# Ordering of the last step's tile-1 scratch write on the Activation queue against the earlier pair reads

A Trainium2 kernel in raw Bass, reviewed for correctness before it was run.

## The reference

~~~python
import numpy as np
import jax
import jax.numpy as jnp
def _softmax(x, axis=-1):
    return jax.nn.softmax(x, axis=axis)
def _gelu(x):
    return jax.nn.gelu(x, approximate=True)
def _silu(x):
    return jax.nn.silu(x)
def _sigmoid(x):
    return jax.nn.sigmoid(x)
def _layernorm(x, axis=-1, eps=1e-05):
    m = jnp.mean(x, axis=axis, keepdims=True)
    v = jnp.var(x, axis=axis, keepdims=True)
    return (x - m) / jnp.sqrt(v + eps)
def _scatter_add(tgt, idx, src, axis=0):
    return tgt.at[idx].add(src)
def _segment_sum(src, seg, n):
    return jax.ops.segment_sum(src, seg, n)
kernel_name = 'mk_dlrm_tower_d1_rec_r8_8edde9'
def setup_inputs(seed: int=0):
    np.random.seed(seed)
    _w = jnp.asarray
    def _rec_inputs():
        import jax
        import jax.numpy as jnp
        _tk = jax.random.key(seed)
        ids = jnp.stack([jax.random.randint(jax.random.fold_in(_tk, 200 + f), (2048,), 0, v, jnp.int32) for f, v in enumerate([1250, 125000, 12500, 1000, 1000, 12500, 1250, 12500, 12500, 1000, 1250, 1000, 1250, 1250, 12500, 12500, 1250, 1000, 1000, 1000, 1000, 12500, 1000, 1250, 1000, 1250, 1250])], axis=1)
        tbl_0 = 0.05 * jax.random.normal(jax.random.fold_in(_tk, 500 + 0), (1250, 128), jnp.float32)
        tbl_1 = 0.05 * jax.random.normal(jax.random.fold_in(_tk, 500 + 1), (125000, 128), jnp.float32)
        tbl_2 = 0.05 * jax.random.normal(jax.random.fold_in(_tk, 500 + 2), (12500, 128), jnp.float32)
        tbl_3 = 0.05 * jax.random.normal(jax.random.fold_in(_tk, 500 + 3), (1000, 128), jnp.float32)
        tbl_4 = 0.05 * jax.random.normal(jax.random.fold_in(_tk, 500 + 4), (1000, 128), jnp.float32)
        tbl_5 = 0.05 * jax.random.normal(jax.random.fold_in(_tk, 500 + 5), (12500, 128), jnp.float32)
        tbl_6 = 0.05 * jax.random.normal(jax.random.fold_in(_tk, 500 + 6), (1250, 128), jnp.float32)
        tbl_7 = 0.05 * jax.random.normal(jax.random.fold_in(_tk, 500 + 7), (12500, 128), jnp.float32)
        tbl_8 = 0.05 * jax.random.normal(jax.random.fold_in(_tk, 500 + 8), (12500, 128), jnp.float32)
        tbl_9 = 0.05 * jax.random.normal(jax.random.fold_in(_tk, 500 + 9), (1000, 128), jnp.float32)
        tbl_10 = 0.05 * jax.random.normal(jax.random.fold_in(_tk, 500 + 10), (1250, 128), jnp.float32)
        tbl_11 = 0.05 * jax.random.normal(jax.random.fold_in(_tk, 500 + 11), (1000, 128), jnp.float32)
        tbl_12 = 0.05 * jax.random.normal(jax.random.fold_in(_tk, 500 + 12), (1250, 128), jnp.float32)
        tbl_13 = 0.05 * jax.random.normal(jax.random.fold_in(_tk, 500 + 13), (1250, 128), jnp.float32)
        tbl_14 = 0.05 * jax.random.normal(jax.random.fold_in(_tk, 500 + 14), (12500, 128), jnp.float32)
        tbl_15 = 0.05 * jax.random.normal(jax.random.fold_in(_tk, 500 + 15), (12500, 128), jnp.float32)
        tbl_16 = 0.05 * jax.random.normal(jax.random.fold_in(_tk, 500 + 16), (1250, 128), jnp.float32)
        tbl_17 = 0.05 * jax.random.normal(jax.random.fold_in(_tk, 500 + 17), (1000, 128), jnp.float32)
        tbl_18 = 0.05 * jax.random.normal(jax.random.fold_in(_tk, 500 + 18), (1000, 128), jnp.float32)
        tbl_19 = 0.05 * jax.random.normal(jax.random.fold_in(_tk, 500 + 19), (1000, 128), jnp.float32)
        tbl_20 = 0.05 * jax.random.normal(jax.random.fold_in(_tk, 500 + 20), (1000, 128), jnp.float32)
        tbl_21 = 0.05 * jax.random.normal(jax.random.fold_in(_tk, 500 + 21), (12500, 128), jnp.float32)
        tbl_22 = 0.05 * jax.random.normal(jax.random.fold_in(_tk, 500 + 22), (1000, 128), jnp.float32)
        tbl_23 = 0.05 * jax.random.normal(jax.random.fold_in(_tk, 500 + 23), (1250, 128), jnp.float32)
        tbl_24 = 0.05 * jax.random.normal(jax.random.fold_in(_tk, 500 + 24), (1000, 128), jnp.float32)
        tbl_25 = 0.05 * jax.random.normal(jax.random.fold_in(_tk, 500 + 25), (1250, 128), jnp.float32)
        tbl_26 = 0.05 * jax.random.normal(jax.random.fold_in(_tk, 500 + 26), (1250, 128), jnp.float32)
        _rk = jax.random.fold_in(_tk, 7)
        r_bottom_mlp_out = 4.13588e-05 + 0.999923 * jax.random.normal(jax.random.fold_in(_rk, 101), (2048, 128), jnp.float32)
        W_top1 = 0.0405887 * jax.random.normal(jax.random.fold_in(_tk, 801), (607, 512), jnp.float32)
        W_top2 = 0.0441942 * jax.random.normal(jax.random.fold_in(_tk, 802), (512, 256), jnp.float32)
        W_top3 = 0.0625 * jax.random.normal(jax.random.fold_in(_tk, 803), (256, 1), jnp.float32)
        b_top1 = jnp.zeros((512,), jnp.float32)
        b_top2 = jnp.zeros((256,), jnp.float32)
        return (r_bottom_mlp_out, ids, tbl_0, tbl_1, tbl_2, tbl_3, tbl_4, tbl_5, tbl_6, tbl_7, tbl_8, tbl_9, tbl_10, tbl_11, tbl_12, tbl_13, tbl_14, tbl_15, tbl_16, tbl_17, tbl_18, tbl_19, tbl_20, tbl_21, tbl_22, tbl_23, tbl_24, tbl_25, tbl_26, W_top1, b_top1, W_top2, b_top2, W_top3)
    r_bottom_mlp_out, ids, tbl_0, tbl_1, tbl_2, tbl_3, tbl_4, tbl_5, tbl_6, tbl_7, tbl_8, tbl_9, tbl_10, tbl_11, tbl_12, tbl_13, tbl_14, tbl_15, tbl_16, tbl_17, tbl_18, tbl_19, tbl_20, tbl_21, tbl_22, tbl_23, tbl_24, tbl_25, tbl_26, W_top1, b_top1, W_top2, b_top2, W_top3 = _rec_inputs()
    def _L0_rec_setup():
        import jax, jax.numpy as jnp
        import numpy as np
        NUM_FEATURES = 27
        def _tril_indices(F):
            idx = []
            for i in range(F):
                for j in range(i):
                    idx.append(i * F + j)
            return np.asarray(idx, dtype=np.int32)
        TRIL_IDX = _tril_indices(NUM_FEATURES)
        key = jax.random.key(seed)
        k1, k2 = jax.random.split(key)
        B, F, D = (8192, NUM_FEATURES, 128)
        features = jax.random.normal(k1, (B, F, D), dtype=jnp.float32)
        bottom_mlp_out = jax.random.normal(k2, (B, D), dtype=jnp.float32)
        return {'features': features, 'bottom_mlp_out': bottom_mlp_out}
    _L0_rec_all = _L0_rec_setup()
    _L0_rec_in = {k: v for k, v in _L0_rec_all.items() if k in ()}
    del _L0_rec_all
    return {'r_bottom_mlp_out': r_bottom_mlp_out, 'ids': ids, 'tbl_0': tbl_0, 'tbl_1': tbl_1, 'tbl_2': tbl_2, 'tbl_3': tbl_3, 'tbl_4': tbl_4, 'tbl_5': tbl_5, 'tbl_6': tbl_6, 'tbl_7': tbl_7, 'tbl_8': tbl_8, 'tbl_9': tbl_9, 'tbl_10': tbl_10, 'tbl_11': tbl_11, 'tbl_12': tbl_12, 'tbl_13': tbl_13, 'tbl_14': tbl_14, 'tbl_15': tbl_15, 'tbl_16': tbl_16, 'tbl_17': tbl_17, 'tbl_18': tbl_18, 'tbl_19': tbl_19, 'tbl_20': tbl_20, 'tbl_21': tbl_21, 'tbl_22': tbl_22, 'tbl_23': tbl_23, 'tbl_24': tbl_24, 'tbl_25': tbl_25, 'tbl_26': tbl_26, 'W_top1': W_top1, 'b_top1': b_top1, 'W_top2': W_top2, 'b_top2': b_top2, 'W_top3': W_top3}
def reference(r_bottom_mlp_out, ids, tbl_0, tbl_1, tbl_2, tbl_3, tbl_4, tbl_5, tbl_6, tbl_7, tbl_8, tbl_9, tbl_10, tbl_11, tbl_12, tbl_13, tbl_14, tbl_15, tbl_16, tbl_17, tbl_18, tbl_19, tbl_20, tbl_21, tbl_22, tbl_23, tbl_24, tbl_25, tbl_26, W_top1, b_top1, W_top2, b_top2, W_top3):
    import jax
    import jax.numpy as jnp
    def _L0_rec_ref(features, bottom_mlp_out):
        import jax, jax.numpy as jnp
        import numpy as np
        NUM_FEATURES = 27
        def _tril_indices(F):
            idx = []
            for i in range(F):
                for j in range(i):
                    idx.append(i * F + j)
            return np.asarray(idx, dtype=np.int32)
        TRIL_IDX = _tril_indices(NUM_FEATURES)
        B = features.shape[0]
        F = features.shape[1]
        interactions = jnp.einsum('bfd,bgd->bfg', features, features)
        interactions = interactions.reshape(B, F * F)
        x = interactions[:, TRIL_IDX]
        return jnp.concatenate([bottom_mlp_out, x], axis=1)
    e = jnp.stack([tbl_0[ids[:, 0]], tbl_1[ids[:, 1]], tbl_2[ids[:, 2]], tbl_3[ids[:, 3]], tbl_4[ids[:, 4]], tbl_5[ids[:, 5]], tbl_6[ids[:, 6]], tbl_7[ids[:, 7]], tbl_8[ids[:, 8]], tbl_9[ids[:, 9]], tbl_10[ids[:, 10]], tbl_11[ids[:, 11]], tbl_12[ids[:, 12]], tbl_13[ids[:, 13]], tbl_14[ids[:, 14]], tbl_15[ids[:, 15]], tbl_16[ids[:, 16]], tbl_17[ids[:, 17]], tbl_18[ids[:, 18]], tbl_19[ids[:, 19]], tbl_20[ids[:, 20]], tbl_21[ids[:, 21]], tbl_22[ids[:, 22]], tbl_23[ids[:, 23]], tbl_24[ids[:, 24]], tbl_25[ids[:, 25]], tbl_26[ids[:, 26]]], axis=1)
    z = _L0_rec_ref(e, r_bottom_mlp_out)
    z = z.reshape(z.shape[0], -1)
    h = jnp.concatenate([z, r_bottom_mlp_out], axis=1)
    h = jnp.maximum(h @ W_top1 + b_top1, 0.0)
    h = jnp.maximum(h @ W_top2 + b_top2, 0.0)
    y = h @ W_top3
    return y
_drawn_inputs = setup_inputs
def setup_inputs(seed=0):
    import zlib
    import numpy as np
    out = dict(_drawn_inputs(seed))
    spreads = {'b_top1': (0.0, 0.1), 'b_top2': (0.0, 0.1)}
    factors = {'tbl_0': 4.857,
     'tbl_1': 5.164,
     'tbl_2': 4.654,
     'tbl_3': 4.077,
     'tbl_4': 4.772,
     'tbl_5': 4.296,
     'tbl_6': 4.782,
     'tbl_7': 4.226,
     'tbl_8': 4.477,
     'tbl_9': 4.932,
     'tbl_10': 4.392,
     'tbl_11': 4.472,
     'tbl_12': 4.465,
     'tbl_13': 4.447,
     'tbl_14': 4.814,
     'tbl_15': 4.901,
     'tbl_16': 4.673,
     'tbl_17': 4.955,
     'tbl_18': 4.263,
     'tbl_19': 4.347,
     'tbl_20': 4.392,
     'tbl_21': 4.932,
     'tbl_22': 4.74,
     'tbl_23': 4.894,
     'tbl_24': 4.417,
     'tbl_25': 4.918,
     'tbl_26': 4.383}
    for name, (base, spread) in spreads.items():
        noise = np.random.default_rng([zlib.crc32(name.encode()), seed]).standard_normal(out[name].shape)
        drawn = base * np.exp(spread * noise) if base else spread * noise
        out[name] = jnp.asarray(drawn.astype(out[name].dtype))
    for name, factor in factors.items():
        out[name] = (out[name] * factor).astype(out[name].dtype)
    return out
~~~

## The kernel before

This version failed with a data race:

~~~text
RaceCondition: Single-core race (core 0)
WRITE(scratch) without proper synchronization with prior op READ(scratch) that updates pairs_loaded to 1456, but this WRITE only waited on pairs_loaded >= 1440. Both are SDMA packets (numbered per (queue, engine) ring, over the whole run, in the order their producers registered them): prior is packets on HWDGE queue of SP (qSPDynamicHW) engines 0,1,2,3,4,5,6,7,8 (#139 on engine 0); current is packets on HWDGE queue of Activation (qActDynamicHW) engines 0,1,2,3,4,5,6,7,8,9,10,11,12,13,14,15 (#4 on engine 0): different DMA queues, and nothing but a waited semaphore orders packets across queues.  [cut]
Prior Instruction I-1025 :  SP DMACopy wait:S[scratch_written]>=R[SP_tmp_1022] out=[dt.float32@x1_set+256:[[1024, 27], [64, 4], [1, 64]]] in=[dt.float32@scratch_set+64:[[2624, 27], [81920, 4], [1, 64]]] queue=qSPDynamicHW mode=Copy oob_is_err=True cce_op=AluOpType.bypass single_packet=False ant_dge_precooked=True  update:S[pairs_loaded]+=16
Current Instruction I-1601 : ACT DMACopy wait:S[prods_free]>=64 out=[dt.float32@scratch_set+1280:[[2560, 128], [1, 864]]] in=[dt.float32@products_set+864:[[1728, 128], [1, 864]]] queue=qActDynamicHW mode=Copy oob_is_err=True cce_op=AluOpType.bypass single_packet=False ant_dge_precooked=True  update:S[scratch_written]+=16
~~~

~~~python
import concourse.bass as bass
from concourse import mybir
from contextlib import ExitStack
BATCH = 2048
DIM = 128
FEATURES = 27
ROWS = [1250, 125000, 12500, 1000, 1000, 12500, 1250, 12500, 12500, 1000, 1250, 1000, 1250, 1250,
        12500, 12500, 1250, 1000, 1000, 1000, 1000, 12500, 1000, 1250, 1000, 1250, 1250]
HIDDEN1, HIDDEN2 = 512, 256
STEP = 256
STEPS = BATCH // STEP
TILES = STEP // 128
NP = 8
PICK_ROWS, PICK_PART = 1000, 125
PICK_CHUNKS = PICK_ROWS // PICK_PART
PICKED = [f for f in range(FEATURES) if ROWS[f] == PICK_ROWS][:NP]
GATHERED = [f for f in range(FEATURES) if f not in PICKED]
SLOTS = GATHERED + PICKED
NG = len(GATHERED)
HALVES = 2
PASSES = [(0, 0), (1, 0), (0, 1)]
SLOT_PAD = 32
QUADS = 4
PROD_ROWS = (QUADS - 1) * SLOT_PAD + FEATURES
GROUPS = 128 // QUADS
GROUPS_PER_USE = 8
USES = GROUPS // GROUPS_PER_USE
COLS = TILES * GROUPS
SHIFTS = FEATURES // 2
WRAP = FEATURES + SHIFTS
CHUNKS = 3
SHIFTS_PER_CHUNK = 4
CUT = FEATURES // CHUNKS
PAIRS_PER_CHUNK = SHIFTS_PER_CHUNK * FEATURES + CUT
KC1 = 1 + CHUNKS
NC1, NC2 = HIDDEN1 // 128, HIDDEN2 // 128
TURN_WIDTH = 4
TURNS = -(-NG // TURN_WIDTH)
STAGES = 4
PICKS = [("pick", n) for n in range(NP)]
TURN = [[("turn", t * TURNS + n) for n in range(TURNS)] for t in range(TILES)]
PROD = [[("prod", t * USES + u) for u in range(USES)] for t in range(TILES)]
H1, H2, Y = [("h1", n) for n in range(NC1)], [("h2", n) for n in range(NC2)], [("y", 0)]
MLP = H1 + H2 + Y
def woven(a, b, lead):
    out, a, b = a[:lead], list(a[lead:]), list(b)
    while a or b:
        out = out + b[:1] + a[:1]
        a, b = a[1:], b[1:]
    return out
OPENING, INNER, CLOSING, AFTER = "opening", "inner", "closing", "after"
ORDER = {
    OPENING: (woven(PICKS, TURN[0] + TURN[1][:1], 2) + TURN[1][1:2] + PROD[0][:2] + TURN[1][2:3] + PROD[0][2:]
              + TURN[1][3:] + PROD[1]),
    INNER: (woven(PICKS, TURN[0] + TURN[1][:1], 1) + TURN[1][1:2] + PROD[0] + woven(H1[:3], TURN[1][2:], 1) + H1[3:]
            + PROD[1][:1] + H2 + PROD[1][1:2] + Y + PROD[1][2:]),
    CLOSING: (woven(PICKS, TURN[0] + TURN[1][:1], 1) + TURN[1][1:2] + woven(PROD[0], TURN[1][2:], 1) + PROD[1]
              + H1 + H2 + Y),
    AFTER: MLP,
}
SHARED = ("pick", "h1", "h2", "y")
def turn_width(q):
    return min(TURN_WIDTH, NG - TURN_WIDTH * (q % TURNS))
def shared_place(kind, item):
    return [x for x in ORDER[kind] if x[0] in SHARED].index(item)
PAIR_READS = []
for _c in range(CHUNKS):
    PAIR_READS += [(_c, r * FEATURES, SHIFTS_PER_CHUNK * _c + r + 1, 0, FEATURES) for r in range(SHIFTS_PER_CHUNK)]
    PAIR_READS += [(_c, SHIFTS_PER_CHUNK * FEATURES, SHIFTS, CUT * _c, CUT)]
LAST_BY_POOL = 4
ALL_TILES = list(range(TILES))
def pair_rows():
    def row(i, k):
        a, b = SLOTS[i], SLOTS[(i + k) % FEATURES]
        hi, lo = max(a, b), min(a, b)
        return DIM + hi * (hi - 1) // 2 + lo
    rows = []
    for c in range(CHUNKS):
        for k in range(SHIFTS_PER_CHUNK * c + 1, SHIFTS_PER_CHUNK * (c + 1) + 1):
            rows += [row(i, k) for i in range(FEATURES)]
        rows += [row(i, SHIFTS) for i in range(CUT * c, CUT * (c + 1))]
    return rows
def build(nc, gather_ids, pick_ids, bottom_t, tables, w_bottom, w_pairs, b1, w2, b2, w3, out):
    fp32, f32r, i32 = mybir.dt.float32, mybir.dt.float32r, mybir.dt.int32
    ALU, ACT = mybir.AluOpType, mybir.ActivationFunctionType
    ctx = ExitStack()
    with ctx:
        def sb(name, shape, dt):
            return ctx.enter_context(nc.sbuf_tensor(name, shape, dt))
        def pb(name, shape, dt):
            return ctx.enter_context(nc.psum_tensor(name, shape, dt))
        def sem(name):
            return ctx.enter_context(nc.semaphore(name))
        gids_all = sb("gids_all", [128, STEPS, TILES * NG], i32)
        gids = [sb(f"gids{p}", [128, TILES * NG], i32) for p in range(2)]
        rows = sb("rows", [128, 2, TILES, NG * DIM], fp32)
        features = sb("features", [128, TILES, GROUPS, QUADS, SLOT_PAD], fp32)
        pids = sb("pids", [128, NP, STEP], i32)
        onehot = sb("onehot", [128, 2, PICK_CHUNKS, STEP], f32r)
        halves = sb("halves", [128, NP, HALVES, PICK_CHUNKS * DIM], f32r)
        products = sb("products", [128, FEATURES, COLS], fp32)
        x1 = sb("x1", [128, KC1, STEP], fp32)
        x1_half = [sb(f"x1_half{h}", [128, KC1, STEP], f32r) for h in range(HALVES)]
        w1_half = [sb(f"w1_half{h}", [128, KC1, HIDDEN1], f32r) for h in range(HALVES)]
        w2_sb = sb("w2_sb", [128, NC1, HIDDEN2], fp32)
        w3_sb = sb("w3_sb", [128, NC2], fp32)
        b1_sb = sb("b1_sb", [128, NC1], fp32)
        b2_sb = sb("b2_sb", [128, NC2], fp32)
        hid1 = sb("hid1", [128, NC1, STEP], fp32)
        hid2 = sb("hid2", [128, NC2, STEP], fp32)
        y_sb = sb("y_sb", [1, STEP], fp32)
        ident = sb("ident", [128, 128], fp32)
        row_id_i = sb("row_id_i", [128, PICK_CHUNKS], i32)
        row_id = sb("row_id", [128, PICK_CHUNKS], fp32)
        table_size = PICK_CHUNKS * DIM
        staged = [rows[0:PICK_PART, 1, n // 2, n % 2 * table_size:(n % 2 + 1) * table_size] for n in range(STAGES)]
        w1_staged = [hid1[:, n * HIDDEN1 // STEP:(n + 1) * HIDDEN1 // STEP, :].rearrange("p a b -> p (a b)")
                     for n in range(2)]
        turned = [pb(f"turned{n}", [128, TURN_WIDTH, 128], fp32) for n in range(2)]
        prods = [pb(f"prods{n}", [128, GROUPS_PER_USE, 128], fp32) for n in range(2)]
        shared = [pb(f"shared{n}", [128, 512], fp32) for n in range(2)]
        scratch = nc.dram_tensor("scratch", (128, WRAP, COLS), fp32, kind="Internal").ap()
        gids_loaded = sem("gids_loaded")
        gids_copied = sem("gids_copied")
        carried = sem("carried")
        pids_loaded = sem("pids_loaded")
        bottom_loaded = sem("bottom_loaded")
        table_loaded = [sem(f"table_loaded{n}") for n in range(STAGES)]
        weights_loaded = sem("weights_loaded")
        w1_loaded = [sem(f"w1_loaded{n}") for n in range(2)]
        w1_added = sem("w1_added")
        w1_split = sem("w1_split")
        w1_high = sem("w1_high")
        x1_high = sem("x1_high")
        x1_split = sem("x1_split")
        ident_zero = sem("ident_zero")
        ident_ready = sem("ident_ready")
        iota_ready = sem("iota_ready")
        consts_ready = sem("consts_ready")
        padded = sem("padded")
        high_ready = sem("high_ready")
        low_ready = sem("low_ready")
        gathered = [[sem(f"gathered{p}{q}") for q in range(TILES * TURNS)] for p in range(2)]
        onehot_ready = sem("onehot_ready")
        shared_full = sem("shared_full")
        shared_free = sem("shared_free")
        turned_full = sem("turned_full")
        turned_free = sem("turned_free")
        prods_full = sem("prods_full")
        prods_free = sem("prods_free")
        scratch_written = sem("scratch_written")
        pairs_loaded = sem("pairs_loaded")
        last_pairs_loaded = sem("last_pairs_loaded")
        y_stored = sem("y_stored")
        def of_tiles(cols, tiles):
            return cols.rearrange("d (g t m) -> d g t m", g=QUADS, t=TILES)[:, :, tiles[0]:tiles[-1] + 1, :]
        def tile_block(rows_of, n_rows, tiles):
            flat = rows_of.rearrange("p j c -> p (j c)")
            cols = len(tiles) * GROUPS
            start = tiles[0] * GROUPS * n_rows
            return flat[:, start:start + n_rows * cols].rearrange("p (j c) -> p j c", j=n_rows)
        PAIR_LOADS = len(PAIR_READS)
        WEIGHT_LOADS = 4
        def first(s):
            return type(s) is int and s == 0
        def shared_before(s):
            return 0 if first(s) else s * (NP + len(MLP)) - len(MLP)
        def shared_bank(s, par, place):
            return shared[place % 2 if first(s) else (par * (NP + len(MLP)) + len(MLP) + place) % 2]
        def write_scratch(queue, tiles):
            src, dst = tile_block(products, FEATURES, tiles), tile_block(scratch, WRAP, tiles)
            queue.dma_start(dst[:, 0:FEATURES, :], src).then_inc(scratch_written, 16)
            queue.dma_start(dst[:, FEATURES:WRAP, :], src[:, 0:SHIFTS, :]).then_inc(scratch_written, 16)
        def read_scratch(queue, tiles, reads, loaded):
            cols = len(tiles) * GROUPS
            by_quad = scratch.rearrange("(g i) j c -> g (i j c)", g=QUADS)
            one_on = WRAP * COLS + cols
            for c, part, shift, i0, n in reads:
                start = tiles[0] * GROUPS * WRAP + i0 * one_on + shift * cols
                src = by_quad[:, start:start + n * one_on].rearrange("g (i x) -> i g x", i=n)[:, :, 0:cols]
                dst = of_tiles(x1[part:part + n, 1 + c, :], tiles).rearrange("q g t m -> q g (t m)")
                queue.dma_start(dst, src).then_inc(loaded, 16)
        def run_steps(engine, body):
            body(0, 0, OPENING)
            with engine.Fori(0, (STEPS - 2) // 2) as i:
                body(i * 2 + 1, 1, INNER)
                body(i * 2 + 2, 0, INNER)
            body(STEPS - 1, 1, CLOSING)
        block = ctx.enter_context(nc.Block())
        @block.gpsimd
        def _(pool):
            nc.gpsimd.memset(ident[:, :], 0.0).then_inc(ident_zero, 1)
            nc.gpsimd.iota(row_id_i[:, :], pattern=[[1, PICK_CHUNKS]], base=0,
                           channel_multiplier=PICK_CHUNKS).then_inc(iota_ready, 1)
            pool.wait_ge(ident_zero, 1)
            nc.gpsimd.affine_select(out=ident[:, :], in_=ident[:, :], compare_op=ALU.not_equal, fill=1.0,
                                    base=0, pattern=[[-1, 128]], channel_multiplier=1).then_inc(ident_ready, 1)
            pool.wait_ge(gids_loaded, 16)
            nc.gpsimd.tensor_copy(gids[0][:, :], gids_all[:, 0, :]).then_inc(gids_copied, 1)
            def step(s, par, k, last=False):
                pool.wait_ge(gids_copied, s + 1)
                pool.sem_inc(carried, 1)
                for t in range(TILES):
                    if not k_is_0(k):
                        pool.wait_ge(turned_full, (s - 2) * (TILES * TURNS) + (t + 1) * TURNS)
                        pool.sem_inc(carried, 1)
                    elif par == 1:
                        pool.wait_ge(low_ready, NP)
                    for g, f in enumerate(GATHERED):
                        pool.indirect_dma_start(
                            rows[:, par, t, g * DIM:(g + 1) * DIM], None, tables[f][:, :],
                            bass.IndirectOffsetOnAxis(ap=gids[par][:, t * NG + g:t * NG + g + 1], axis=0),
                        ).then_inc(gathered[par][t * TURNS + g // TURN_WIDTH], 16)
                    if t == 0 and not last:
                        if not (k_is_0(k) and par == 0):
                            for q in range(TILES * TURNS):
                                pool.wait_ge(gathered[1 - par][q], 16 * turn_width(q) * (k + par))
                            pool.sem_inc(carried, 1)
                        nc.gpsimd.tensor_copy(gids[1 - par][:, :], gids_all[:, s + 1, :]).then_inc(gids_copied, 1)
            def k_is_0(k):
                return type(k) is int and k == 0
            step(0, 0, 0)
            step(1, 1, 0)
            with pool.Fori(1, STEPS // 2 - 1) as i:
                step(i * 2, 0, i)
                step(i * 2 + 1, 1, i)
            step(STEPS - 2, 0, STEPS // 2 - 1)
            step(STEPS - 1, 1, STEPS // 2 - 1, last=True)
            pool.wait_ge(scratch_written, STEPS * 32 + 32)
            read_scratch(pool, [1], PAIR_READS[-LAST_BY_POOL:], last_pairs_loaded)
        @block.sync
        def _(sp):
            def load_pids(s):
                sp.dma_start(pids[:, :, :], pick_ids[s, :, :].partition_broadcast(128)).then_inc(pids_loaded, 16)
            def load_bottom(s):
                sp.dma_start(x1[:, 0, :], bottom_t[s, :, :]).then_inc(bottom_loaded, 16)
            def store_y(s):
                sp.dma_start(out[s, :, :], y_sb[:, :]).then_inc(y_stored, 16)
            def finish_y(s, kind):
                sp.wait_ge(shared_free, shared_before(s) + shared_place(kind, Y[0]) + 1)
                store_y(s - 1)
                sp.wait_ge(y_stored, s * 16)
            sp.dma_start(gids_all[:, :, :], gather_ids[:, :, :]).then_inc(gids_loaded, 16)
            load_pids(0)
            for n, f in enumerate(PICKED):
                if n >= STAGES:
                    sp.wait_ge(low_ready, n - STAGES + 1)
                sp.dma_start(staged[n % STAGES], tables[f].rearrange("(p c) d -> p (c d)", p=PICK_PART)
                             ).then_inc(table_loaded[n % STAGES], 16)
            sp.dma_start(w1_staged[0], w_bottom[0, :, :]).then_inc(w1_loaded[0], 16)
            sp.dma_start(w1_staged[1], w_bottom[1, :, :]).then_inc(w1_loaded[1], 16)
            for c in range(CHUNKS):
                if c == 0:
                    sp.wait_ge(w1_added, 1)
                else:
                    sp.wait_ge(w1_split, c)
                sp.dma_start(w1_staged[(c + 1) % 2][0:PAIRS_PER_CHUNK, :], w_pairs[c, :, :]
                             ).then_inc(w1_loaded[(c + 1) % 2], 16)
            def relayout(s, tiles=ALL_TILES):
                sp.wait_ge(prods_free, s * (TILES * USES) + (tiles[-1] + 1) * USES)
                write_scratch(sp, tiles)
                sp.wait_ge(scratch_written, s * 32 + 32)
                read_scratch(sp, tiles, PAIR_READS, pairs_loaded)
            def step(s, par, kind):
                if kind != CLOSING:
                    sp.wait_ge(onehot_ready, s * NP + NP)
                    load_pids(s + 1)
                if kind == INNER:
                    finish_y(s, kind)
                elif kind == CLOSING:
                    sp.wait_ge(x1_split, s)
                load_bottom(s)
                if kind != CLOSING:
                    relayout(s)
                else:
                    relayout(s, [0])
                    sp.wait_ge(scratch_written, s * 32 + 64)
                    read_scratch(sp, [1], PAIR_READS[:-LAST_BY_POOL], last_pairs_loaded)
                    finish_y(s, kind)
            run_steps(sp, step)
            sp.wait_ge(shared_free, shared_before(STEPS) + len(MLP))
            store_y(STEPS - 1)
            sp.wait_ge(y_stored, 16 * STEPS)
        @block.scalar
        def _(act):
            def load_weights():
                act.dma_start(w2_sb[:, :, :], w2.rearrange("(c p) n -> p c n", p=128)).then_inc(weights_loaded, 16)
                act.dma_start(w3_sb[:, :], w3[:, :]).then_inc(weights_loaded, 16)
                act.dma_start(b1_sb[:, :], b1[:, :]).then_inc(weights_loaded, 16)
                act.dma_start(b2_sb[:, :], b2[:, :]).then_inc(weights_loaded, 16)
            def high_half(n):
                act.wait_ge(table_loaded[n % STAGES], 16 * (n // STAGES + 1))
                nc.scalar.copy(halves[0:PICK_PART, n, 0, :], staged[n % STAGES]).then_inc(high_ready, 1)
            for n in range(STAGES):
                high_half(n)
                if n == 0:
                    load_weights()
            def copy_shared(s, par, kind, item):
                what, n = item
                place = shared_place(kind, item)
                src = shared_bank(s, par, place)[:, 0:STEP]
                act.wait_ge(shared_full, shared_before(s) + place + 1)
                if item == H1[0]:
                    act.wait_ge(weights_loaded, 16 * WEIGHT_LOADS)
                    act.wait_ge(w1_split, KC1)
                if what == "pick":
                    ins = nc.scalar.copy(features[:, :, :, :, NG + n].rearrange("d t m g -> d g t m"),
                                         src.rearrange("d (g t m) -> d g t m", g=QUADS, t=TILES))
                elif what == "h1":
                    ins = nc.scalar.activation(hid1[:, n, :], src, ACT.Relu, bias=b1_sb[:, n:n + 1])
                elif what == "h2":
                    ins = nc.scalar.activation(hid2[:, n, :], src, ACT.Relu, bias=b2_sb[:, n:n + 1])
                else:
                    if kind == AFTER:
                        act.wait_ge(y_stored, 16 * (STEPS - 1))
                    ins = nc.scalar.copy(y_sb[0:1, :], src[0:1, :])
                ins.then_inc(shared_free, 1)
            def copy_turned(s, q):
                t, n = divmod(q, TURNS)
                act.wait_ge(turned_full, s * (TILES * TURNS) + q + 1)
                width = turn_width(q)
                dst = features[:, t, :, :, TURN_WIDTH * n:TURN_WIDTH * n + width].rearrange("d m g f -> d g m f")
                nc.scalar.copy(dst, turned[q % 2][:, 0:width, :].rearrange("d f (g m) -> d g m f", g=QUADS)
                               ).then_inc(turned_free, 1)
            def copy_products(s, q, kind):
                t, u = divmod(q, USES)
                if q == 0 and first(s):
                    act.wait_ge(padded, 1)
                elif q == 0:
                    act.wait_ge(scratch_written, s * 32)
                act.wait_ge(prods_full, s * (TILES * USES) + q + 1)
                if kind == CLOSING:
                    dst, m0 = tile_block(products, FEATURES, [t]), GROUPS_PER_USE * u
                else:
                    dst, m0 = products, t * GROUPS + GROUPS_PER_USE * u
                for g in range(QUADS):
                    quad = slice(SLOT_PAD * g, min(SLOT_PAD * (g + 1), PROD_ROWS))
                    last = nc.scalar.copy(dst[quad, :, m0:m0 + GROUPS_PER_USE].rearrange("p j m -> p m j"),
                                          prods[q % 2][quad, :, FEATURES * g:FEATURES * (g + 1)])
                last.then_inc(prods_free, 1)
                if kind == CLOSING and q == TILES * USES - 1:
                    act.wait_ge(prods_free, STEPS * (TILES * USES))
                    write_scratch(act, [t])
            def step(s, par, kind):
                for item in ORDER[kind]:
                    if item[0] == "turn":
                        copy_turned(s, item[1])
                    elif item[0] == "prod":
                        copy_products(s, item[1], kind)
                    else:
                        if kind == OPENING and item[1] + STAGES < NP:
                            high_half(item[1] + STAGES)
                        copy_shared(s, par, kind, item)
            run_steps(act, step)
            step(STEPS, 0, AFTER)
        @block.vector
        def _(dve):
            nc.vector.memset(features[:, :, :, :, FEATURES:SLOT_PAD], 0.0)
            nc.vector.memset(products[SLOT_PAD * (QUADS - 1):, :, :], 0.0).then_inc(padded, 1)
            dve.wait_ge(iota_ready, 1)
            nc.vector.tensor_copy(row_id[:, :], row_id_i[:, :]).then_inc(consts_ready, 1)
            dve.wait_ge(consts_ready, 1)
            def low_half(n):
                dve.wait_ge(high_ready, n + 1)
                nc.vector.tensor_tensor(halves[0:PICK_PART, n, 1, :], staged[n % STAGES],
                                        halves[0:PICK_PART, n, 0, :].bitcast(fp32),
                                        ALU.subtract).then_inc(low_ready, 1)
            def split_w1():
                for c in range(KC1):
                    used = slice(0, DIM if c == 0 else PAIRS_PER_CHUNK)
                    here = w1_staged[c % 2][used, :]
                    if c == 0:
                        for n in range(2):
                            dve.wait_ge(w1_loaded[n], 16)
                        nc.vector.tensor_tensor(here, here, w1_staged[1], ALU.add).then_inc(w1_added, 1)
                        dve.wait_ge(w1_added, 1)
                    else:
                        dve.wait_ge(w1_loaded[c % 2], 16 * (c // 2 + 1 + c % 2))
                    nc.vector.tensor_copy(w1_half[0][used, c, :], here).then_inc(w1_high, 1)
                    dve.wait_ge(w1_high, c + 1)
                    nc.vector.tensor_tensor(w1_half[1][used, c, :], here, w1_half[0][used, c, :].bitcast(fp32),
                                            ALU.subtract).then_inc(w1_split, 1)
            def split_x1(s, tiles=ALL_TILES):
                if type(s) is int and s == STEPS - 1:
                    dve.wait_ge(shared_full, shared_before(s) + shared_place(CLOSING, H1[-1]) + 1)
                dve.wait_ge(bottom_loaded, s * 16 + 16)
                if tiles[0] == 0:
                    dve.wait_ge(pairs_loaded, s * (16 * PAIR_LOADS) + 16 * PAIR_LOADS)
                else:
                    dve.wait_ge(last_pairs_loaded, 16 * PAIR_LOADS)
                splits = s + 1 + tiles[0]
                blocks = [(slice(0, DIM), 0)] + [(slice(0, PAIRS_PER_CHUNK), 1 + c) for c in range(CHUNKS)]
                for used, c in blocks:
                    last = nc.vector.tensor_copy(of_tiles(x1_half[0][used, c, :], tiles), of_tiles(x1[used, c, :], tiles))
                last.then_inc(x1_high, 1)
                dve.wait_ge(x1_high, splits)
                for used, c in blocks:
                    last = nc.vector.tensor_tensor(of_tiles(x1_half[1][used, c, :], tiles), of_tiles(x1[used, c, :], tiles),
                                                   of_tiles(x1_half[0][used, c, :], tiles).bitcast(fp32), ALU.subtract)
                last.then_inc(x1_split, 1)
            def step(s, par, kind):
                dve.wait_ge(pids_loaded, s * 16 + 16)
                for n in range(NP):
                    if n >= 2:
                        if kind == OPENING:
                            low_half(n)
                        dve.wait_ge(shared_full, shared_before(s) + shared_place(kind, PICKS[n - 2]) + 1)
                    elif n == 0 and kind != OPENING:
                        dve.wait_ge(prods_full, (s - 1) * (TILES * USES) + 1)
                    for c in range(PICK_CHUNKS):
                        last = nc.vector.tensor_scalar(onehot[0:PICK_PART, (par * NP + n) % 2, c, :],
                                                       pids[0:PICK_PART, n, :],
                                                       row_id[0:PICK_PART, c:c + 1], None, ALU.is_equal)
                    last.then_inc(onehot_ready, 1)
                    if kind == OPENING and n == 1:
                        low_half(0)
                        low_half(1)
                if kind == OPENING:
                    split_w1()
                else:
                    split_x1(s - 1)
            run_steps(dve, step)
            for t in range(TILES):
                split_x1(STEPS - 1, [t])
        @block.tensor
        def _(pe):
            pe.wait_ge(ident_ready, 1)
            def pick(s, par, n, dst):
                pe.wait_ge(onehot_ready, s * NP + n + 1)
                if first(s):
                    pe.wait_ge(low_ready, n + 1)
                for half in range(HALVES):
                    for c in range(PICK_CHUNKS):
                        last = nc.tensor.matmul(dst, halves[0:PICK_PART, n, half, c * DIM:(c + 1) * DIM],
                                                onehot[0:PICK_PART, (par * NP + n) % 2, c, :],
                                                start=(half == 0 and c == 0),
                                                stop=(half == HALVES - 1 and c == PICK_CHUNKS - 1))
                return last
            def layer1(s, n, kind, dst):
                cols = slice(128 * n, 128 * n + 128)
                if n == 0:
                    pe.wait_ge(w1_split, KC1)
                    pe.wait_ge(x1_split, s if kind != AFTER else s - 1 + TILES)
                for c in range(KC1):
                    used = slice(0, DIM if c == 0 else PAIRS_PER_CHUNK)
                    for wh, xh in PASSES:
                        last = nc.tensor.matmul(dst, w1_half[wh][used, c, cols], x1_half[xh][used, c, :],
                                                start=(c == 0 and (wh, xh) == PASSES[0]),
                                                stop=(c == KC1 - 1 and (wh, xh) == PASSES[-1]))
                return last
            def layer2(n, dst):
                for c in range(NC1):
                    last = nc.tensor.matmul(dst, w2_sb[:, c, 128 * n:128 * n + 128],
                                            hid1[:, c, :],
                                            start=(c == 0), stop=(c == NC1 - 1))
                return last
            def layer3(dst):
                for c in range(NC2):
                    last = nc.tensor.matmul(dst, w3_sb[:, c:c + 1], hid2[:, c, :],
                                            start=(c == 0), stop=(c == NC2 - 1))
                return last
            def fill_shared(s, par, kind, item):
                what, n = item
                place = shared_place(kind, item)
                dst = shared_bank(s, par, place)[:, 0:STEP]
                if not (first(s) and place < 2):
                    pe.wait_ge(shared_free, shared_before(s) + place - 1)
                if what == "pick":
                    last = pick(s, par, n, dst)
                elif what == "h1":
                    last = layer1(s, n, kind, dst)
                elif what == "h2":
                    pe.wait_ge(shared_free, shared_before(s) + shared_place(kind, H1[-1]) + 1)
                    last = layer2(n, dst)
                else:
                    pe.wait_ge(shared_free, shared_before(s) + shared_place(kind, H2[-1]) + 1)
                    last = layer3(dst[0:1, :])
                last.then_inc(shared_full, 1)
            def transpose_rows(s, par, q):
                t, n = divmod(q, TURNS)
                pe.wait_ge(gathered[par][q], (s - par) * (8 * turn_width(q)) + 16 * turn_width(q))
                if not (first(s) and q < 2):
                    pe.wait_ge(turned_free, s * (TILES * TURNS) + q - 1)
                for j in range(turn_width(q)):
                    g = TURN_WIDTH * n + j
                    last = nc.tensor.transpose(turned[q % 2][:, j, :], rows[:, par, t, g * DIM:(g + 1) * DIM],
                                               ident[:, :])
                last.then_inc(turned_full, 1)
            def pair_products(s, kind, q):
                t, u = divmod(q, USES)
                if u == 0:
                    pe.wait_ge(turned_free, s * (TILES * TURNS) + (t + 1) * TURNS)
                    if t == 0:
                        pe.wait_ge(shared_free, shared_before(s) + shared_place(kind, PICKS[-1]) + 1)
                if not (first(s) and q < 2):
                    pe.wait_ge(prods_free, s * (TILES * USES) + q - 1)
                for j in range(GROUPS_PER_USE):
                    group = features[:, t, GROUPS_PER_USE * u + j, :, :]
                    last = nc.tensor.matmul(prods[q % 2][0:PROD_ROWS, j, 0:QUADS * FEATURES], group.rearrange("d g f -> d (g f)")[:, 0:PROD_ROWS],
                                            group[:, :, 0:FEATURES], start=True, stop=True)
                last.then_inc(prods_full, 1)
            def step(s, par, kind):
                for item in ORDER[kind]:
                    if item[0] == "turn":
                        transpose_rows(s, par, item[1])
                    elif item[0] == "prod":
                        pair_products(s, kind, item[1])
                    else:
                        fill_shared(s, par, kind, item)
            run_steps(pe, step)
            step(STEPS, 0, AFTER)
def kernel(**inputs):
    import numpy as np
    import concourse.bacc as bacc
    from concourse.bass_utils import run_bass_kernel_spmd
    a = {name: np.asarray(x) for name, x in inputs.items()}
    ids, w1 = a["ids"], a["W_top1"]
    def in_product_order(x):
        return x.reshape(STEPS, TILES, QUADS, GROUPS, -1).transpose(0, 2, 1, 3, 4).reshape(STEPS, STEP, -1)
    laid = {
        "gather_ids": ids[:, GATHERED].reshape(STEPS, TILES, 128, NG).transpose(2, 0, 1, 3)
                      .reshape(128, STEPS, TILES * NG),
        "pick_ids": in_product_order(ids[:, PICKED]).transpose(0, 2, 1),
        "bottom_t": in_product_order(a["r_bottom_mlp_out"]).transpose(0, 2, 1),
        "w_bottom": np.stack([w1[:DIM], w1[-DIM:]]),
        "w_pairs": w1[pair_rows()].reshape(CHUNKS, PAIRS_PER_CHUNK, HIDDEN1),
        "b1": a["b_top1"].reshape(NC1, 128).T,
        "w2": a["W_top2"],
        "b2": a["b_top2"].reshape(NC2, 128).T,
        "w3": a["W_top3"].reshape(NC2, 128).T,
    }
    laid.update({f"tbl_{f}": a[f"tbl_{f}"] for f in range(FEATURES)})
    laid = {name: np.ascontiguousarray(x) for name, x in laid.items()}
    nc = bacc.Bacc("TRN2", target_bir_lowering=False, num_devices=1)
    ap = {name: nc.dram_tensor(f"in_{name}", x.shape, mybir.dt.from_np(x.dtype), kind="ExternalInput").ap()
          for name, x in laid.items()}
    out = nc.dram_tensor("out_y", (STEPS, 1, STEP), mybir.dt.float32, kind="ExternalOutput").ap()
    build(nc, ap["gather_ids"], ap["pick_ids"], ap["bottom_t"], [ap[f"tbl_{f}"] for f in range(FEATURES)],
          ap["w_bottom"], ap["w_pairs"], ap["b1"], ap["w2"], ap["b2"], ap["w3"], out)
    r = run_bass_kernel_spmd(nc, [{f"in_{name}": x for name, x in laid.items()}], core_ids=[0])
    y = r.results[0]["out_y"].reshape(STEPS, QUADS, TILES, GROUPS)
    return y.transpose(0, 2, 1, 3).reshape(BATCH, 1)
~~~

## The change

In the last step the pair relayout is split by tile. SP writes and reads tile 0 of `scratch`, while the Activation engine writes tile 1 itself as soon as its own product copies are done, and SP and Pool share the tile-1 reads. The change makes the Activation engine also wait until every pair read of the previous step has landed, so that its write cannot overtake reads of the old full-width layout in the same DRAM buffer.

~~~diff
--- before.py
+++ after.py
@@ -339,8 +339,9 @@
                                           prods[q % 2][quad, :, FEATURES * g:FEATURES * (g + 1)])
                 last.then_inc(prods_free, 1)
                 if kind == CLOSING and q == TILES * USES - 1:
                     act.wait_ge(prods_free, STEPS * (TILES * USES))
+                    act.wait_ge(pairs_loaded, s * (16 * PAIR_LOADS))
                     write_scratch(act, [t])
             def step(s, par, kind):
                 for item in ORDER[kind]:
                     if item[0] == "turn":
~~~

## The check

The check is the build for the chip, then a run in the instruction-level simulator with its race detector on. The run must end, and the outputs must be finite and agree with the reference within bounds. The ways it can end:

A. it passes
B. a data race: two accesses to the same memory (SBUF, PSUM or DRAM) that nothing orders, a PSUM bank conflict among them
C. a semaphore race: a wait that different increments can meet, or an increment or clear that is not ordered with a wait and can change what the wait sees
D. deadlock or hang: instructions wait on each other for ever, whether the build finds the cycle, the simulator stops, or the run times out
E. NaN or inf turns up in an output or on the way
F. wrong values: finite, but they differ from the reference by more than the check allows
G. a read of memory that was never written or still holds another tile's data, or an access out of bounds
H. the build refuses the kernel: no space, an operand or instruction that the hardware rules do not allow, or a check of the builder such as low-precision accumulation
I. the chip stops the program with an error

## The review, before the run

**The reported race.** `PAIR_LOADS` is 15, so each step adds 240 to `pairs_loaded`. Step 6's reads take it from 1440 to 1680. In CLOSING `s` is the int 7, so `act.wait_ge(pairs_loaded, s * (16 * PAIR_LOADS))` waits for 1680, which is all of step 6.

Step 7's tile-0 reads also increment `pairs_loaded`, but they cannot stand in for step 6's. SP issues them after `sp.wait_ge(x1_split, s)`, and DVE reaches `x1_split` 7 only after its own wait for 1680. The second Activation DMA follows in program order. This race is closed.

**Deadlock.** Step 6's reads need `prods_free` 56 and step 6's `finish_y`. Both come from work that precedes the new wait in Activation's program, so no cycle appears.

**`scratch` bytes.** Tile 0 uses elements 0..1279 of each partition row and tile 1 uses 1280..2559. The largest row read is 26+13 = 39 of 40. The tile-0 reads and the tile-1 write are disjoint.

**`products`.** Closing copies use flat 0..863 and 864..1727. Step 6's scratch writes are finished by `act.wait_ge(scratch_written, s * 32)`, which is 224. Safe.

**`x1` and `x1_half`.**
- - Tile-1 loads by SP and Pool touch different chunks or partitions, and columns disjoint from tile 0.
- Pool's wait for 288 covers SP's writes, which were issued after `x1_split` 7.
- DVE waits for the closing H1 before it overwrites `x1_half`.
- `x1_high` reaches 8 then 9, and PE's AFTER wait is 8-1+2 = 9.

**`last_pairs_loaded`.** SP adds 11 loads and Pool adds 4. The only wait is for all 15. No smaller set of these loads can meet that wait.

**`y_sb`, shared banks, PSUM.** `shared_before(7)` is 98, the closing Y wait is 113 and the end is 120. PSUM uses 2+4+2 = 8 banks. Numerics and operand shapes are untouched by the change.

**`scratch_written`: the least trusted place.** It stands at 224 before step 7. SP's tile-0 `write_scratch(sp, tiles)` adds 32, and Activation's `write_scratch(act, [t])` adds 32 to the same semaphore. The waits for 288 need all four DMAs and are sound.

SP's intermediate `sp.wait_ge(scratch_written, s * 32 + 32)` asks for 256. It means SP's own two writes, but any 32 meets it. Nothing puts Activation's two DMAs after SP's writes or after that wait. Activation waits for `prods_free` 64, its own counter, and now for `pairs_loaded` 1680, which concerns step 6 only.

A legal schedule shows the fault:
1. Step 6's reads land, and DVE is slow in `split_x1(6)`, so SP is held at `x1_split` 7.
2. Activation finishes its eighth product copy, passes both waits, and its two writes land: 224+32 = 256.
3. SP issues its tile-0 writes, finds 256 already reached, and reads tile 0 of `scratch` before those writes land.

A mix of one DMA from each queue also reaches 256. The Trainium skill's DMA page ("DMA: Bandwidth & Descriptors") warns of exactly this: DMAs in flight together on one semaphore can fill each other's count.

In likely timing SP's two writes land while Activation is still copying tile 1, so the values would probably be right. A detector that checks ordering should still object to Activation's increments. The earlier run stopped at Activation's write to `scratch`, before those increments arrived, so it says nothing in favour of this wait. A separate semaphore for the Activation writes would remove the ambiguity.

Passing remains possible if the detector judges a wait only by the increments that met it in the simulated order.

Chances: A 0.29, B 0.07, C 0.58, D 0.02, E 0.005, F 0.015, G 0.01, H 0.005, I 0.005.

Forecast: C

## The result

The version failed with a semaphore race.

~~~text
SemaphoreRace: Activation (I-1602) increments semaphore 151:scratch_written from 256 to 272 and is not ordered after SP (I-1048)'s wait for it >= 256, which can be met by SP (I-1045) (incremented it to 240), SP (I-1046) (incremented it to 256) and also by SP (I-1046) (incremented it to 256) and this update: on hardware the wait may pass after either.
~~~

## The repair

A later version passed the same check. Against the failing version:

~~~diff
--- before.py
+++ after.py
@@ -150,6 +150,8 @@
         prods_free = sem("prods_free")
         scratch_written = sem("scratch_written")
         pairs_loaded = sem("pairs_loaded")
+        last_scratch_written = sem("last_scratch_written")
+        last_pairs_by_pool = sem("last_pairs_by_pool")
         last_pairs_loaded = sem("last_pairs_loaded")
         y_stored = sem("y_stored")
         def of_tiles(cols, tiles):
@@ -167,10 +169,10 @@
             return 0 if first(s) else s * (NP + len(MLP)) - len(MLP)
         def shared_bank(s, par, place):
             return shared[place % 2 if first(s) else (par * (NP + len(MLP)) + len(MLP) + place) % 2]
-        def write_scratch(queue, tiles):
+        def write_scratch(queue, tiles, written):
             src, dst = tile_block(products, FEATURES, tiles), tile_block(scratch, WRAP, tiles)
-            queue.dma_start(dst[:, 0:FEATURES, :], src).then_inc(scratch_written, 16)
-            queue.dma_start(dst[:, FEATURES:WRAP, :], src[:, 0:SHIFTS, :]).then_inc(scratch_written, 16)
+            queue.dma_start(dst[:, 0:FEATURES, :], src).then_inc(written, 16)
+            queue.dma_start(dst[:, FEATURES:WRAP, :], src[:, 0:SHIFTS, :]).then_inc(written, 16)
         def read_scratch(queue, tiles, reads, loaded):
             cols = len(tiles) * GROUPS
             by_quad = scratch.rearrange("(g i) j c -> g (i j c)", g=QUADS)
@@ -226,8 +228,9 @@
                 step(i * 2 + 1, 1, i)
             step(STEPS - 2, 0, STEPS // 2 - 1)
             step(STEPS - 1, 1, STEPS // 2 - 1, last=True)
-            pool.wait_ge(scratch_written, STEPS * 32 + 32)
-            read_scratch(pool, [1], PAIR_READS[-LAST_BY_POOL:], last_pairs_loaded)
+            pool.wait_ge(x1_split, STEPS - 1)
+            pool.wait_ge(last_scratch_written, 32)
+            read_scratch(pool, [1], PAIR_READS[-LAST_BY_POOL:], last_pairs_by_pool)
         @block.sync
         def _(sp):
             def load_pids(s):
@@ -258,7 +261,7 @@
                              ).then_inc(w1_loaded[(c + 1) % 2], 16)
             def relayout(s, tiles=ALL_TILES):
                 sp.wait_ge(prods_free, s * (TILES * USES) + (tiles[-1] + 1) * USES)
-                write_scratch(sp, tiles)
+                write_scratch(sp, tiles, scratch_written)
                 sp.wait_ge(scratch_written, s * 32 + 32)
                 read_scratch(sp, tiles, PAIR_READS, pairs_loaded)
             def step(s, par, kind):
@@ -274,7 +277,7 @@
                     relayout(s)
                 else:
                     relayout(s, [0])
-                    sp.wait_ge(scratch_written, s * 32 + 64)
+                    sp.wait_ge(last_scratch_written, 32)
                     read_scratch(sp, [1], PAIR_READS[:-LAST_BY_POOL], last_pairs_loaded)
                     finish_y(s, kind)
             run_steps(sp, step)
@@ -341,7 +344,7 @@
                 if kind == CLOSING and q == TILES * USES - 1:
                     act.wait_ge(prods_free, STEPS * (TILES * USES))
                     act.wait_ge(pairs_loaded, s * (16 * PAIR_LOADS))
-                    write_scratch(act, [t])
+                    write_scratch(act, [t], last_scratch_written)
             def step(s, par, kind):
                 for item in ORDER[kind]:
                     if item[0] == "turn":
@@ -388,7 +391,8 @@
                 if tiles[0] == 0:
                     dve.wait_ge(pairs_loaded, s * (16 * PAIR_LOADS) + 16 * PAIR_LOADS)
                 else:
-                    dve.wait_ge(last_pairs_loaded, 16 * PAIR_LOADS)
+                    dve.wait_ge(last_pairs_loaded, 16 * (PAIR_LOADS - LAST_BY_POOL))
+                    dve.wait_ge(last_pairs_by_pool, 16 * LAST_BY_POOL)
                 splits = s + 1 + tiles[0]
                 blocks = [(slice(0, DIM), 0)] + [(slice(0, PAIRS_PER_CHUNK), 1 + c) for c in range(CHUNKS)]
                 for used, c in blocks:
~~~

## Which parts matter

Each of these was run through the same check:

- only the part of the repair at lines 153 to 153 (from `last_pairs_loaded = sem("last_pairs_loaded")`) of the failing version: failed with a semaphore race, as before
- the repair without its part at lines 229 to 230 (from `pool.wait_ge(scratch_written, STEPS * 32 + 32)`) of the failing version: deadlocked ("DeadlockException: Deadlock detected! / simulate(): machine quiescent with 48 timeline(s) still parked — deadlock: /   core 0 I-1079: parked on SemWait { wait: SyncWait { sync_type: semaphore, id: 146, ant_name: Some("shared_free"), wait_mode: sem_ge_imm, wait_value: Some(120), wait_reg: None }, receive_overhead_ns: 0 }")
- the repair without its part at lines 277 to 277 (from `sp.wait_ge(scratch_written, s * 32 + 64)`) of the failing version: deadlocked ("DeadlockException: Deadlock detected! / simulate(): machine quiescent with 40 timeline(s) still parked — deadlock: /   core 0 I-1065: parked on SemWait { wait: SyncWait { sync_type: semaphore, id: 151, ant_name: Some("scratch_written"), wait_mode: sem_ge_imm, wait_value: Some(288), wait_reg: None }, receive_overhead_ns: 0 }")

## Why

**The fault.** Two queues raise one semaphore, and one wait means only the increments of the first queue. `write_scratch` ends both of its DMAs with `.then_inc(scratch_written, 16)`. In the closing step SP calls it through `relayout(s, [0])`, and Activation calls it with `write_scratch(act, [t])`.

**The arithmetic.** Steps 0 to 6 add 32 each, so `scratch_written` stands at 224 when step 7 begins. SP then issues its two tile-0 writes and executes `sp.wait_ge(scratch_written, s * 32 + 32)`, which asks for 256. In the simulated order SP's I-1045 brought the count to 240 and I-1046 to 256. Activation's I-1602 then raised it from 256 to 272.

The tool names a second way to 256: I-1046 and the Activation update, that is 224+16+16 with I-1045 still missing. I-1045 is the earlier of SP's two writes. With an Activation increment in the count, SP may read tile 0 of `scratch` before both of its own writes have landed.

Nothing excludes that. Before its writes Activation waits for `prods_free` 64, and for `pairs_loaded` 1680, which is the end of step 6's reads. Neither depends on SP's tile-0 writes or on SP's wait for 256.

The added line `act.wait_ge(pairs_loaded, s * (16 * PAIR_LOADS))` does not cause this. The shared count was already in the earlier version, which stopped at Activation's write with a data race. The passing version keeps the added line.

**What removes it.** The repair passes the semaphore into `write_scratch`. SP passes `scratch_written` and Activation passes `last_scratch_written`. After that 256 can be reached only by all of SP's own writes, so the wait again means that tile 0 has landed. This cures the ordering and does not merely quiet the checker.

The two waits for 288 have to move with it. With only SP counting, `scratch_written` ends at 8×32 = 256. The runs show both consequences:
- With SP's `s * 32 + 64` kept, the tool shows a wait on `scratch_written` for 288 that never ends.
- With Pool's old wait kept, the run deadlocked, and the printed waiter is parked on `shared_free` 120. By the code, Pool's last reads are then never issued. DVE's wait for them comes before its last `x1_split`, PE's AFTER layers wait for that split, and SP's final wait for 120 stands behind them.

Declaring the new semaphores alone failed as before.

**Other lines of the repair.** `pool.wait_ge(x1_split, STEPS - 1)` restores an order that the old wait for 288 carried. That wait needed SP's closing writes, which SP issues only after `x1_split` 7. Without it, by reading, Pool could overwrite `x1` while DVE still splits step 6. It was removed only together with the wait below it, so its own effect was not run.

`last_pairs_by_pool` is not tied to the reported message. The old wait for 16×15 on `last_pairs_loaded` needed all 11 SP loads and all 4 Pool loads. Whether the check passes without that separate count was not run. In the failing run's simulated timing the bad order did not occur, since SP's two writes had reached 256 before Activation's update; the message reports a missing order, not a wrong value.

## On a chip

It could do harm on a chip: if an Activation increment arrives before one of SP's, SP can read tile 0 of `scratch` before it is fully written, and the last step's results can come out finite but wrong. This rests on the code and on the Trainium skill's DMA page ("DMA: Bandwidth & Descriptors"), which says that DMAs in flight on one semaphore can fill each other's count; no run on a chip is shown.

## The review in hindsight

The review chose the right letter and the right wait. The deciding step was to ask, for the intermediate wait, which increments can supply its value: "It means SP's own two writes, but any 32 meets it." It then checked that Activation's two preconditions, one of them new, concern step 6 and its own counter, so neither orders its DMAs after SP's. It also named the mix of one DMA from each queue, which is the combination the tool printed.

It did not let the earlier data-race report count as evidence for this wait, since that run stopped before the increments arrived.

Its repair remark was incomplete: "A separate semaphore for the Activation writes would remove the ambiguity." The two waits for 288 would then never be met, and with either of them kept the run deadlocked. The review's own line "Pool's wait for 288 covers SP's writes, which were issued after `x1_split` 7" also names an order that the separate semaphore would take away from Pool.

## What to carry to other kernels

When a second queue begins to raise an existing semaphore, list every wait on it and ask which sets of increments add up to each value. A wait for the full total may be sound while a smaller wait on the same count is not. When the increments are split onto separate semaphores, re-count every wait that counted both: left as it is, it may never be met, and once moved it may lose an order that it carried. A fix for a first reported race may only let the run reach the next one, so re-count the semaphores around the whole handoff.
